# A change to a kernel

A Trainium2 kernel in Tile. Each change is traced through the code before it is run; then its result is given, and at the end why.

## The inputs

From the reference program:

~~~python
kernel_name = 'mk_gnn_ffn_d2_gnn_r16_b8f389'
~~~

The reference program's inputs, by name, type and shape:

~~~text
x: float32 [3125, 256]
src: int32 [100000]
dst: int32 [100000]
edge_weight: float32 [100000]
L0_gnn_weight: float32 [5, 256, 256]
L0_gnn_w_ih: float32 [768, 256]
L0_gnn_w_hh: float32 [768, 256]
L0_gnn_b_ih: float32 [768]
L0_gnn_b_hh: float32 [768]
L0_ffn_W1: float32 [256, 1024]
L0_ffn_b1: float32 [1024]
L0_ffn_Wg: float32 [1024, 8]
L0_ffn_bg: float32 [8]
L0_ffn_Wd: float32 [8, 1024, 256]
L0_ffn_bd: float32 [8, 256]
L1_gnn_W: float32 [8, 256, 32]
L1_gnn_a: float32 [8, 160]
L1_ffn_gate_w: float32 [256, 16]
L1_ffn_gate_b: float32 [16]
L1_ffn_w1: float32 [16, 256, 512]
L1_ffn_b1: float32 [16, 512]
L1_ffn_w2: float32 [16, 512, 256]
L1_ffn_b2: float32 [16, 256]
L1_ffn_gamma: float32 [256]
L1_ffn_beta: float32 [256]
~~~

## The kernel

This version passes the check below. Parts that the changes do not touch are left out, as marked.

~~~python
from contextlib import ExitStack
import concourse.bass as bass
import concourse.tile as tile
from concourse import mybir
from concourse._compat import with_exitstack
F32 = mybir.dt.float32
F32R = mybir.dt.float32r
BF = mybir.dt.bfloat16
I32 = mybir.dt.int32
AF = mybir.ActivationFunctionType
ALU = mybir.AluOpType
AX = mybir.AxisListType
# ... lines 13 to 15 left out
P = 128
# ... lines 17 to 19 left out
NT = 25
NP = NT * P
# ... lines 22 to 24 left out
NCS = 832
# ... lines 26 to 38 left out
HID = 1024
# ... lines 40 to 46 left out
NI = 2 * NT
NS = MT1 * 2
EX = GEXP
def split(nc, hi, lo, v):
    nc.scalar.copy(hi, v)
    nc.vector.tensor_tensor(lo, v, hi.bitcast(F32), ALU.subtract)
# ... lines 53 to 79 left out
def tables(keep,tc,dram,src_c,dst_c,w_c,src_r,tab,rec,ident,loads,first,also):
# ... lines 81 to 92 left out
    before=cp.tile([P,P],F32,name="before")
    nc.vector.tensor_scalar(before,ti,0.0,None,op0=ALU.is_gt)
# ... lines 95 to 111 left out
    with tc.tile_pool(name="tp0",bufs=1) as tp:
# ... lines 113 to 147 left out
    wk=st.enter_context(tc.tile_pool(name="twk",bufs=2))
    pa=st.enter_context(tc.tile_pool(name="tpa",bufs=2,space=PSUM))
    ended=[]
    def adjacency():
        mk0=wk.tile([P,2],F32,name="mk0",bufs=1); nc.vector.memset(mk0,0.0)
# ... lines 153 to 158 left out
        def sums(k,same,nxt):
            b=k//8
            if k%8==0: B[b,"s"]=pa.tile([P,16,3],F32,name="sums")
            for i in range(2):
                ops=[(same[j][:,(2+i)*P:(3+i)*P],2*k+j) for j in range(i,2)]
                if nxt: ops+=[(nxt[j][:,i*P:(i+1)*P],2*k+2+j) for j in range(2)]
                for n,(l,c) in enumerate(ops):
                    nc.tensor.matmul(B[b,"s"][:,k%8*2+i],l,w3[:,c],start=(n==0),stop=(n==len(ops)-1))
        def scatter(b):
            nonlocal turn
            vals=wk.tile([P,16],F32,name="vals",bufs=NBT)
            nc.vector.tensor_reduce(vals,B.pop((b,"s")),AX.X,ALU.add)
            mk=B.pop((b,"m"))
            tt=wk.tile([P,16],F32,name="tt")
            v=lambda x: x.rearrange("p (w a) -> p w a",a=4)
            nc.vector.scalar_tensor_tensor(v(tt),v(mk),0.0,spare[:,None,:].to_broadcast([P,4,4]),op0=ALU.is_equal,op1=ALU.mult)
            idx=wk.tile([P,16],I32,name="idx",bufs=NBT)
# ... lines 176 to 190 left out
        for k in range(NC//2):
            if k%8==0: B[k//8,"m"]=wk.tile([P,16],F32,name="mk",bufs=3)
            mk=B[k//8,"m"][:,k%8*2:k%8*2+2]
            cnt=wk.tile([P,2],F32,name="cnt")
            same=[]
            for i in range(2):
                c=2*k+i; n=(3+i)*P
                t=wk.tile([P,n],BF,name=f"same{i}",bufs=3)
# ... lines 199 to 215 left out
    def onehots(pool,c0,n,na,hi):
        lo=pool.tile([P,n,P],BF,name="lo")
        if na:
# ... lines 219 to 221 left out
            nc.scalar.activation(lo[:,0:na],d,AF.Relu,bias=1.0,scale=-1.0)
        if na<n:
            nc.vector.tensor_tensor(lo[:,na:],niob[:,None,:].to_broadcast([P,n-na,P]),nlo[:,c0+na:c0+n,None].to_broadcast([P,n-na,P]),ALU.is_equal)
        if hi is not None:
            nc.vector.tensor_tensor(hi,iob[:,None,0:NT].to_broadcast([P,16,NT]),hib[:,c0:c0+16,None].to_broadcast([P,16,NT]),ALU.is_equal)
        return lo
    tot=pn.tile([P,NT],F32,name="num")
    base=cp.tile([P,NT],F32,name="base")
    def counts(first):
        with tc.tile_pool(name="tcn",bufs=3) as cn:
            ops=[]
            for c0 in range(0,NC,8):
                yield
                if c0%16==0: hi=cn.tile([P,16,NT],BF,name="hi")
                lo=onehots(cn,c0,8,5,None if c0%16 else hi)
                yield
                for a in ops: nc.tensor.matmul(*a[:3],start=(a[3]==0),stop=(a[3]==NC-1))
                ops=[(tot,lo[:,i],hi[:,c0%16+i],c0+i) for i in range(8)]
                next(first,None)
                yield
            for a in ops: nc.tensor.matmul(*a[:3],start=(a[3]==0),stop=(a[3]==NC-1))
            yield
    def bases():
        with tc.tile_pool(name="tb",bufs=1) as tb:
# ... lines 246 to 261 left out
    slot=cp.tile([P,NC],F32,name="slot")
    cnt2=cp.tile([P,NC],F32,name="cnt2")
    f=lambda t: t.rearrange("p n c -> p (n c)")
    def ranks(rk,p1,also):
        def lows(lo,c0,a,b):
            nc.vector.tensor_tensor(lo[:,a:b],niob[:,None,:].to_broadcast([P,b-a,P]),nlo[:,c0+a:c0+b,None].to_broadcast([P,b-a,P]),ALU.is_equal)
        def begin(b):
            c0=b*16
            lo=rk.tile([P,16,P],BF,name="lo"); hi=rk.tile([P,16,NT],BF,name="hi",bufs=3)
            d=rk.tile([P,RA,P],BF,name="d")
            for i in range(RA): nc.scalar.activation(d[:,i],iob,AF.Abs,bias=nlo[:,c0+i:c0+i+1])
            nc.scalar.activation(lo[:,0:RA],d,AF.Relu,bias=1.0,scale=-1.0)
            lows(lo,c0,RA,RA+3)
            yield
            nc.vector.tensor_tensor(hi,iob[:,None,0:NT].to_broadcast([P,16,NT]),hib[:,c0:c0+16,None].to_broadcast([P,16,NT]),ALU.is_equal)
            yield
            lows(lo,c0,RA+3,RA+6)
            yield
            lows(lo,c0,RA+6,16)
            yield
            num=pn.tile([P,16,NT],F32,name="num")
            for i in range(16): nc.tensor.matmul(num[:,i],lo[:,i],hi[:,i],start=True,stop=True)
            nc.scalar.copy(cnc[:,:,1:17].rearrange("p n c -> p c n"),num)
            nxt.append((lo,hi))
# ... lines 286 to 301 left out
        def finish(b,g,ct,hi):
            c0=b*16
            gm=rk.tile([P,16,NT],F32,name="gm",bufs=1)
            nc.vector.tensor_tensor(gm,g,hi,ALU.mult)
# ... lines 306 to 316 left out
        for b in range(NBT):
            c0=b*16
            lo,hi=nxt.pop(0)
# ... lines 320 to 323 left out
            def rank(q):
# ... lines 325 to 331 left out
                for i in range(4): nc.tensor.transpose(tp[:,i],lo[:,q*4+i],identb)
# ... lines 333 to 369 left out
            last=finish(b,g,ct,hi)
# ... lines 371 to 377 left out
    with tc.manual_schedule(engines={mybir.EngineType.PE,mybir.EngineType.DVE}):
        next(pairs,None)
        with gpr, tc.tile_pool(name="gprp",bufs=2,space=PSUM) as prp:
# ... lines 381 to 384 left out
        with tc.tile_pool(name="gno",bufs=2) as pre, tc.tile_pool(name="rwk",bufs=2) as rk, tc.tile_pool(name="tps",bufs=1,space=PSUM) as p1:
# ... lines 386 to 405 left out
class Gated:
# ... lines 407 to 462 left out
    def run(self,tab,order,x1,xn1):
# ... lines 464 to 492 left out
        def make_gates(l,c0,wd,pa):
# ... lines 494 to 504 left out
            def prod(o,ih,hh):
                ps=pp.tile([P,512],F32,name="pg",bufs=3)
                ops=[]
                for on,w,v in ((hh,whh,S["hh"]),(ih,V,S["ag"])):
                    if on: ops+=[(w[a],v[b],k) for k in range(KF) for a,b in ((0,0),(0,1),(1,0))]
                for n,(w,v,k) in enumerate(ops):
                    nc.tensor.matmul(ps[:,0:wd],w[:,k,o*P:(o+1)*P],v[:,k,0:wd],start=(n==0),stop=(n==len(ops)-1))
# ... lines 512 to 568 left out
        live=[]
# ... lines 570 to 580 left out
                    at=ga.tile([P,TB,512],F32R,name="at",bufs=3)[:,0:nb,0:wd]
# ... lines 582 to 614 left out
        self.before=pool.tile([P,P],BF,name=f"be{name}")
        nc.vector.tensor_scalar(self.before,ti,0.0,None,op0=ALU.is_gt)
# ... lines 617 to 630 left out
        at=fw.tile([P,8,E],F32,name="at")[:,0:n]
# ... lines 632 to 693 left out
def ffn0(tc,xn,W1,b1,Wg,bg,Wd,bd,yt,pall,ident,down,dram,beside):
# ... lines 695 to 697 left out
    hd=dram.tile([NP,HID],F32,name="hd")
    xn3=xn.rearrange("(t p) d -> p t d",p=P)
    hd3=hd.rearrange("(t p) d -> p t d",p=P)
    Wdh=fp.tile([P,GEXP,KH,D],F32R,name="Wdh"); Wdl=fp.tile([P,GEXP,KH,D],F32R,name="Wdl")
    with tc.tile_pool(name="f1c",bufs=1,reuse_waits="tile") as fc:
# ... lines 703 to 708 left out
      with tc.tile_pool(name="f1",bufs=2,reuse_waits="tile") as fw, tc.tile_pool(name="f1p",bufs=2,space=PSUM,reuse_waits="tile") as pp:
# ... lines 710 to 808 left out
    with tc.tile_pool(name="f2a",bufs=1,reuse_waits="tile") as fa, tc.tile_pool(name="f2ap",bufs=1,space=PSUM,reuse_waits="tile") as pp:
# ... lines 810 to 815 left out
    with tc.tile_pool(name="f2",bufs=2,reuse_waits="tile") as fw, tc.tile_pool(name="f2p",bufs=2,space=PSUM,reuse_waits="tile") as pp:
        aside=beside()
        def rows(m):
            hr=fw.tile([P,HID],F32,name="hr",bufs=4)
            nc.gpsimd.indirect_dma_start(out=hr,out_offset=None,in_=hd[:,:],in_offset=bass.IndirectOffsetOnAxis(ap=idg[:,m:m+1],axis=0))
# ... lines 821 to 831 left out
            py=pp.tile([P,D],F32,name="py")
# ... lines 833 to 847 left out
class Nodes:
# ... lines 849 to 852 left out
    def setup(self):
        tc,nc=self.tc,self.tc.nc
        with tc.tile_pool(name="np0",bufs=1,reuse_waits="tile") as pool:
# ... lines 856 to 875 left out
    def run(self,x1,yt,ysc,pall,x2,tab_d,hs_hi,hs_lo,ident):
# ... lines 877 to 879 left out
        with tc.tile_pool(name="n1",bufs=2,reuse_waits="tile") as fw, tc.tile_pool(name="n1p",bufs=3,space=PSUM,reuse_waits="tile") as pp:
# ... lines 881 to 931 left out
BC = 16
NB = NCS // BC
GB = BC // 2
RD = ()
HY = (1, 3)
class Edges:
    def __init__(self,tc,pool,dram,g1_a):
# ... lines 939 to 953 left out
        self.c0r=cp.tile([1,NB],F32,name="c0r")
# ... lines 955 to 971 left out
    def setup(self,keep,rec,recw,ident):
# ... lines 973 to 976 left out
        rsl=dram.tile([NB,P,P],F32,name="rsl")
        esl=dram.tile([NB,P,P],F32,name="esl")
        cfl=dram.tile([NCS],F32,name="cfl")
        cbl=dram.tile([NCS],F32,name="cbl")
        ohl=dram.tile([NB,2,P],F32,name="ohl")
        self.til,self.lol,self.rsl,self.esl,self.cfl,self.cbl,self.ohl=til,lol,rsl,esl,cfl,cbl,ohl
        with tc.tile_pool(name="ep",bufs=1,reuse_waits="tile") as ep, tc.tile_pool(name="epp",bufs=2,space=PSUM,reuse_waits="tile") as epp:
            rc=ep.tile([P,NCS],I32,name="rc")
            q=nc.sync.dma_start(rc,rec.rearrange("(p c) t -> p (c t)",p=P))
            for j in recw: tc.add_manual_dep(q.ins,j.name,SYNC(),reason="the edges by source")
            yield
            srf=ep.tile([P,NCS],F32,name="srf")
            self.dsti=keep.tile([P,NCS],I32,name="dsti"); self.lof=keep.tile([P,NCS],F32,name="lof")
            nc.vector.tensor_single_scalar(self.dsti,rc,(1<<SH)-1,op=ALU.bitwise_and)
            lof=self.lof
            self.sources(rc,srf,lof)
            edge=ep.tile([1,P],F32,name="edge_"); nc.vector.memset(edge,-5.0)
            nc.sync.dma_start(lin[None,0:P],edge)
            nc.sync.dma_start(lin[None,NSL+P:NSL+2*P],edge)
            for dst,srct,off in ((lin,srf,P),(lol,lof,0)):
                for b in range(0,NCS,P):
                    n=min(P,NCS-b)
                    ps=epp.tile([P,P],F32,name="tp0")
                    nc.tensor.transpose(ps[0:n,:],srct[:,b:b+n],ident)
                    rw=ep.tile([P,P],BF if dst is lol else F32,name="rwl" if dst is lol else "rw",bufs=3)
                    nc.scalar.copy(rw[0:n,:],ps[0:n,:])
                    nc.sync.dma_start(dst[off+b*P:off+(b+n)*P].rearrange("(a b) -> a b",b=P),rw[0:n,:])
                    yield
        with tc.tile_pool(name="eq",bufs=1,reuse_waits="tile") as ep:
            Q=104; S8=NCS//Q
            cur=ep.tile([Q,S8,P],F32,name="cur")
            nc.sync.dma_start(cur,lin[P:P+NSL].rearrange("(q s p) -> q s p",s=S8,p=P))
            for shift,lt,ct in ((-1,rsl,cfl),(1,esl,cbl)):
                oth=ep.tile([Q,S8,P],F32,name="oth")
                nc.sync.dma_start(oth,lin[P+shift:P+shift+NSL].rearrange("(q s p) -> q s p",s=S8,p=P))
                f=oth
                nc.vector.tensor_tensor(f,cur,oth,ALU.not_equal)
                nc.vector.tensor_scalar_mul(f,f,-BIG)
                lv=lt.rearrange("b (j q h) p -> j q b h p",j=4,q=4)
                for s8 in range(S8):
                    for hf in range(2):
                        nc.sync.dma_start(lv[s8%4,hf*2+s8//4],f[hf::2,s8,None,:].to_broadcast([NB,HEADS,P]))
                    yield
                m=ep.tile([Q,S8],F32,name="m_",bufs=2)
                nc.vector.tensor_reduce(m,f,AX.X,ALU.min)
                nc.sync.dma_start(ct.rearrange("(q s) -> q s",s=S8),m)
            lastb=ep.tile([NB,1],BF,name="lastb"); lastc=ep.tile([NB,1],F32,name="lastc")
            nc.sync.dma_start(lastb,lol.rearrange("(b s) -> b s",b=NB)[:,BC*P-1:BC*P])
            nc.vector.tensor_copy(lastc,lastb)
            oh2=ep.tile([NB,2,P],F32,name="oh2")
            nc.vector.tensor_scalar(oh2[:,0],iota_r[0:NB],lastc,None,op0=ALU.is_equal)
            nc.vector.tensor_scalar(oh2[:,1],iota_r[0:NB],lastc,None,op0=ALU.not_equal)
            nc.sync.dma_start(ohl[:,:,:],oh2)
            nc.sync.dma_start(c0r,rsl[:,0,0:1].rearrange("b s -> s b"))
            nc.vector.tensor_scalar(c0r,c0r,0.0,None,op0=ALU.is_equal)
            tf=ep.tile([1,NG],F32,name="tf")
            nc.sync.dma_start(tf,lin[P:P+NSL].rearrange("(g s) -> g s",s=2*P)[:,0:1].rearrange("g s -> s g"))
            nc.vector.tensor_scalar_min(tf,tf,float(NP-1))
            tid=ep.tile([1,NG],I32,name='tid'); nc.vector.tensor_copy(tid,tf)
            nc.vector.tensor_single_scalar(tid,tid,7,op=ALU.logical_shift_right)
            nc.sync.dma_start(til[:,:],tid)
    def sources(self,rc,srf,lof):
        nc=self.tc.nc
        nc.vector.tensor_single_scalar(rc,rc,SH,op=ALU.logical_shift_right)
        nc.vector.tensor_copy(srf,rc)
        nc.vector.tensor_single_scalar(rc,rc,127,op=ALU.bitwise_and)
        nc.vector.tensor_copy(lof,rc)
        neg=rc.bitcast(F32)
        nc.vector.tensor_scalar(neg,srf,float(NP),-1000.0,op0=ALU.is_ge,op1=ALU.mult)
        nc.vector.tensor_add(lof,lof,neg)
    def run(self,rec,tab_d,hs_hi,hs_lo,acc,ident):
        tc,nc,iota_p,iota_r,ones,wa,c0r=self.tc,self.tc.nc,self.iota_p,self.iota_r,self.ones,self.wa,self.c0r
        til,lol,rsl,esl,cfl,cbl,ohl=self.til,self.lol,self.rsl,self.esl,self.cfl,self.cbl,self.ohl
        st=ExitStack()
        cp=st.enter_context(tc.tile_pool(name="ec",bufs=1,reuse_waits="tile"))
        dsti,lof=self.dsti,self.lof
        hdp=st.enter_context(tc.tile_pool(name="hdp",bufs=11,reuse_waits="tile"))
        wk=st.enter_context(tc.tile_pool(name="wk",bufs=2,reuse_waits="tile"))
        ps_h=st.enter_context(tc.tile_pool(name="ps_h",bufs=2,space=PSUM,reuse_waits="tile"))
        ps_t=st.enter_context(tc.tile_pool(name="ps_t",bufs=1,space=PSUM,reuse_waits="tile"))
        ps_a=st.enter_context(tc.tile_pool(name="ps_a",bufs=1,space=PSUM,reuse_waits="tile"))
# ... lines 1058 to 1063 stand in the diff
        perm=lambda ap: ap.rearrange("o (j q h) -> o h q j",j=4,q=4)
        hqj=lambda ap: ap.rearrange("o h (q j) -> o h q j",q=4)
        def loads(k):
            b=blk[k]={"hd":[],"lt":[],"ohT":[],"oh":[],"ab":{},"df":{},"v":{}}
            for nm,l in (("rs",rsl),("es",esl)):
                t=wk.tile([P,P],F32,name=nm,bufs=3)
                nc.sync.dma_start(t,l[k])
                b[nm]=t
            b["cf"]=wk.tile([1,HEADS,17],F32,name="cf",bufs=3)
            b["cb"]=wk.tile([1,HEADS,17],F32,name="cb",bufs=3)
            nc.vector.memset(b["cf"][:,:,0],-BIG)
            nc.vector.memset(b["cb"][:,:,16],-BIG)
            nc.sync.dma_start(b["cf"][:,:,1:17],cfl[None,None,k*BC:(k+1)*BC].to_broadcast([1,HEADS,BC]))
            nc.sync.dma_start(b["cb"][:,:,0:16],cbl[None,None,k*BC:(k+1)*BC].to_broadcast([1,HEADS,BC]))
            b["tid"]=wk.tile([1,GB],I32,name="tid_",bufs=4)
            nc.sync.dma_start(b["tid"],til[:,k*GB:(k+1)*GB])
            if k:
                b["oh1"]=wk.tile([1,2,P],F32,name="oh1",bufs=3)
                nc.sync.dma_start(b["oh1"],ohl[k-1:k])
            b["l32"]=wk.tile([P,4,4,HEADS],F32,name="l32")
        def gathers(k,s):
            b=blk[k]
            t=hdp.tile([P,QC,R],F32,name="hd")
            for c in range(QC):
                nc.gpsimd.indirect_dma_start(out=t[:,c],out_offset=None,in_=tab_d[:,:],
                    in_offset=bass.IndirectOffsetOnAxis(ap=dsti[:,k*BC+s*QC+c:k*BC+s*QC+c+1],axis=0))
            b["hd"].append(t)
            lt=wk.tile([P,QC*P],BF,name="loT",bufs=4)
            nc.sync.dma_start(lt,lol[None,(k*BC+s*QC)*P:(k*BC+(s+1)*QC)*P].to_broadcast([P,QC*P]))
            b["lt"].append(lt)
        def rows(k,s):
            b=blk[k]
            o=wk.tile([P,QC*P],F32R,name="ohT",bufs=4)
            lt=b["lt"][s]
            if s in RD:
                nc.vector.tensor_scalar(o,lt,iota_p[:,0:1],None,op0=ALU.is_equal)
            else:
                nc.scalar.activation(lt,lt,AF.Abs,bias=self.niota_p)
                nc.scalar.activation(o,lt,AF.Relu,bias=1.0,scale=-1.0)
            b["ohT"].append(o)
        def a_id(k,g):
            blk[k]["v"][g]=nc.tensor.value_load(blk[k]["tid"][0:1,g:g+1],min_val=0,max_val=NT-1)
        def a_hs(k,g):
            b=blk[k]; s,gl=divmod(g,2)
            v=b["v"].pop(g)
            hp=ps_h.tile([P,2,512],F32,name="hp")
            for c in range(2):
                l=b["ohT"][s][:,(gl*2+c)*P:(gl*2+c+1)*P]
                nc.tensor.matmul(hp[:,c,0:R],l,hs_hi[:,bass.ds(v,1)].rearrange("p a r -> p (a r)"),start=True,stop=False)
                nc.tensor.matmul(hp[:,c,0:R],l,hs_lo[:,bass.ds(v,1)].rearrange("p a r -> p (a r)"),start=False,stop=True)
            b["hp",g]=hp
        def a_df(k,g):
            b=blk[k]; s,gl=divmod(g,2); hp=b.pop(("hp",g))
            df=b["df"][g]=wk.tile([P,2,R],F32,name="df",bufs=3)
            nc.vector.tensor_tensor(df,b["hd"][s][:,gl*2:gl*2+2],hp[:,:,0:R],ALU.subtract)
        def a_t(k,g):
            b=blk[k]; df=b["df"].pop(g); s,gl=divmod(g,2)
            dT=ps_t.tile([P,2,2,P],F32,name="dT")
            for c in range(2):
                for half in range(2):
                    nc.tensor.transpose(dT[:,half,c],df[:,c,half*P:(half+1)*P],ident)
            ab=b["ab"][g]=wk.tile([P,2,2,2,P],F32,name="ab",bufs=3)
            nc.scalar.activation(ab[:,0],dT,AF.Abs)
            nc.scalar.activation(ab[:,1],dT,AF.Square)
            nc.scalar.copy(b["l32"][:,gl*2:gl*2+2,s],df[:,:,D:R])
        def a_red(k,q):
            b=blk[k]
            if q==0: b["al"]=ps_a.tile([P,P],F32,name="al")
            al=b["al"]
            for kind in range(2):
                for half in range(2):
                    for j in range(4):
                        ab=b["ab"][q*2+j//2]
                        nc.tensor.matmul(al[32*j:32*j+32,:],wa[:,kind,half,q],ab[:,kind,half,j%2],
                            start=(q==0 and kind==0 and half==0),stop=False,tile_position=(0,32*j),skip_group_check=True)
        def maxima(k):
            b=blk[k]; al=b["al"]
            rv=lambda t: t.rearrange("o h c -> o (h c)")[:,::-1]
            fl=lambda t: t.rearrange("o h c -> o (h c)")
            for j in range(4):
                nc.tensor.matmul(al[32*j:32*j+32,:],b["l32"][:,j].rearrange("p q h -> p (q h)"),ident,start=False,stop=True,
                    tile_position=(0,32*j),skip_group_check=True)
            yield
            t=wk.tile([P,P],F32,name="t02")
            nc.scalar.activation(t,al,AF.Copy,scale=0.2)
            yield
            alpha=wk.tile([P,P],F32,name="alpha")
            nc.vector.tensor_tensor(alpha,t,al,ALU.max)
            mf=wk.tile([P,P],F32,name="mf")
            nc.vector.tensor_tensor_scan(mf,b["rs"],alpha,-BIG,op0=ALU.add,op1=ALU.max)
            yield
            m=ps_m.tile([P,512],F32,name="pm")
            nc.tensor.matmul(m[0:1,0:P],mf[:,P-1:P],ident,start=True,stop=True)
            yield
            d1=wk.tile([1,HEADS,17],F32,name="d1")
            nc.scalar.copy(hqj(d1[:,:,1:17]),perm(m[0:1,0:P]))
            nc.scalar.copy(d1[:,:,0],(blk[k-1]["S"] if k else carry0)[:,:,16])
            yield
            S=b["S"]=wk.tile([1,HEADS,17],F32,name="S",bufs=3)
            nc.vector.tensor_tensor_scan(fl(S),fl(b["cf"]),fl(d1),-BIG,op0=ALU.add,op1=ALU.max)
            yield
            r=wk.tile([1,P],F32,name="rowm")
            nc.scalar.copy(perm(r),hqj(S[:,:,0:16]))
            yield
            nc.tensor.matmul(m[:,128:129],r,ones[:,0:1],start=True,stop=True)
            yield
            mf2=wk.tile([P,P],F32,name="mf2")
            nc.vector.tensor_tensor_scan(mf2,b["rs"],alpha,m[:,128:129],op0=ALU.add,op1=ALU.max)
            mb=wk.tile([P,P],F32,name="mb")
            nc.vector.tensor_tensor_scan(mb[:,::-1],b["es"][:,::-1],mf2[:,::-1],-BIG,op0=ALU.add,op1=ALU.max)
            yield
            nc.tensor.matmul(m[0:1,256:256+P],mb[:,0:1],ident,start=True,stop=True)
            yield
            d2=wk.tile([1,HEADS,17],F32,name="d2")
            nc.gpsimd.memset(d2[:,:,16],-BIG)
            nc.scalar.copy(hqj(d2[:,:,0:16]),perm(m[0:1,256:256+P]))
            yield
            U=wk.tile([1,HEADS,17],F32,name="U")
            nc.vector.tensor_tensor_scan(rv(U),rv(b["cb"]),rv(d2),-BIG,op0=ALU.add,op1=ALU.max)
            if k:
                fr=wk.tile([1,HEADS],F32,name="fr")
                nc.vector.tensor_sub(fr,S[:,:,0],U[:,:,0])
            yield
            r=wk.tile([1,P],F32,name="rowm")
            nc.scalar.copy(perm(r),hqj(U[:,:,1:17]))
            if k: nc.scalar.activation(fr,fr,AF.Exp,scale=c0r[:,k:k+1])
            yield
            nc.tensor.matmul(m[:,129:130],r,ones[:,0:1],start=True,stop=True)
            yield
            mm=wk.tile([P,P],F32,name="mm")
            nc.vector.tensor_tensor_scan(mm[:,::-1],b["es"][:,::-1],mf2[:,::-1],m[:,129:130],op0=ALU.add,op1=ALU.max)
            nc.vector.tensor_sub(mm,alpha,mm)
            yield
            ew=wk.tile([P,P],F32,name="ew")
            nc.scalar.activation(ew,mm,AF.Exp)
            yield
            if k:
                nc.tensor.matmul(m[:,136:144],b["oh1"][:,0],fr,start=True,stop=False)
                nc.tensor.matmul(m[:,136:144],b["oh1"][:,1],ones,start=False,stop=True)
            nc.tensor.transpose(m[:,384:512],ew,ident)
            yield
            for q in range(4):
                nc.scalar.copy(b["hd"][q][:,:,D:R],m[:,384:512].rearrange("p (j q h) -> p q j h",j=4,q=4)[:,q])
            if k:
                b["sc"]=wk.tile([P,HEADS],F32,name="sc")
                nc.scalar.copy(b["sc"],m[:,136:144])
            yield
        def c_id(k,g):
            blk[k]["u",g]=nc.vector.value_load(blk[k]["tid"][0:1,g:g+1],min_val=0,max_val=NT-1)
        def c_start(k):
            if k:
                u=blk[k-1]["u",GB-1]
                a=acc[:,bass.ds(u,1),0:D].rearrange("p a (h o) -> p (a h) o",o=HD)
                nc.vector.tensor_tensor(a,a,blk[k]["sc"][:,:,None].to_broadcast([P,HEADS,HD]),ALU.mult)
                a=acc[:,bass.ds(u,1),D:R].rearrange("p a h -> p (a h)")
                nc.vector.tensor_tensor(a,a,blk[k]["sc"],ALU.mult)
        def c_oh(k,s):
            c0=k*BC+s*QC
            o=[wk.tile([P,2,P],ty,name=f"ohs{i}",bufs=1) for i,ty in ((0,F32),(1,F32R))] if s in HY else [wk.tile([P,QC,P],F32,name="ohs",bufs=1)]
# ... lines 1223 to 1228 stand in the diff
            h=blk[k]["hd"][s]
# ... lines 1230 to 1247 stand in the diff
            b=blk[k]; u=b["u",g]
            a=acc[:,bass.ds(u,1)].rearrange("p a r -> p (a r)")
            nc.vector.tensor_tensor(a,a,b["ag"],ALU.add)
        LAG=2*GB
        def at(f,t,n=GB):
            if 0<=t<NB*n: f(*divmod(t,n))
        with tc.manual_schedule(engines={mybir.EngineType.PE,mybir.EngineType.DVE,mybir.EngineType.Activation}):
            part=iter(())
            for t in range(NB*GB+LAG+1):
                k,g=divmod(t,GB); q=t//2
                if t==0:
                    loads(0); loads(1)
                    for i in range(2): at(gathers,i,4)
                    rows(0,0); rows(0,1); a_id(0,0); a_id(0,1); a_hs(0,0)
                elif g==0 and k+1<NB: loads(k+1)
                if t%2==0: at(gathers,q+2,4)
                c=t-LAG
                next(part,None)
                at(c_id,c)
                at(a_df,t)
                at(c_add,c-1)
                if c>=0 and g==0 and c<NB*GB: c_start(c//GB)
                next(part,None)
                if c%2==0: at(c_hi,c//2,4)
                at(a_t,t-1)
                if t%2 and t>=3: at(a_red,q-1,4)
                at(a_id,t+2)
                at(a_hs,t+1)
                at(c_mm,c)
                if g==1 and 0<k<=NB: part=maxima(k-1)
                next(part,None)
                if t%2: at(rows,q+2,4)
                if c%2: at(c_w,c//2+1,4)
                else:
                    at(c_oh,c//2+1,4); at(c_lo,c//2,4)
        st.close()
def ffn1(ctx,tc,x3,xn,y0,gw,gb,w1,b1,w2,b2,gamma,beta,out,ident,down,dram):
    nc=tc.nc
    st=ExitStack()
    fp=st.enter_context(tc.tile_pool(name="qp",bufs=1,reuse_waits="tile"))
    xnd=dram.tile([NP,D],F32,name="xnd"); xnd3=xnd.rearrange("(t p) d -> p t d",p=P)
    yt=dram.tile([2*NP+MT1*TS,D],F32,name="yt1"); yt3=yt[0:2*NP,:].rearrange("(k t p) d -> p k t d",p=P,k=2)
    gam=fp.tile([P,D],F32,name="gam"); bet=fp.tile([P,D],F32,name="bet")
    nc.scalar.dma_start(gam,gamma[None,:].to_broadcast([P,D])); nc.scalar.dma_start(bet,beta[None,:].to_broadcast([P,D]))
    gs=fp.tile([P,2,NT],F32,name="gs")
    b1s=fp.tile([P,MT1,KM],F32,name="b1s")
    idg=fp.tile([P,NS],I32,name="idg1"); idy=fp.tile([P,NS],I32,name="idy1")
    eid=fp.tile([P,MT1],I32,name="eid1")
    for t0 in range(0,NT,5): nc.scalar.dma_start(xnd3[:,t0:t0+5],xn[:,t0:t0+5])
    fc=st.enter_context(tc.tile_pool(name="qc",bufs=1,reuse_waits="tile"))
    with tc.tile_pool(name="qw",bufs=2,reuse_waits="tile") as fw:
        gwt=fc.tile([P,KF,32],F32,name="gwt"); nc.vector.memset(gwt,0.0); nc.scalar.dma_start(gwt[:,:,0:MEXP],gw.rearrange("(k p) f -> p k f",p=P))
        gbb=fc.tile([P,MEXP],F32,name="gbb"); nc.scalar.dma_start(gbb,gb[None,:].to_broadcast([P,MEXP]))
        b2t=fc.tile([MEXP,D],F32,name="b2t"); nc.scalar.dma_start(b2t,b2)
        b1r=fc.tile([MEXP,MF],F32,name="b1r"); nc.scalar.dma_start(b1r,b1)
        ti=fc.tile([P,P],I32,name="ti1"); nc.gpsimd.iota(ti,pattern=[[1,P]],base=0,channel_multiplier=-1)
        before=fc.tile([P,P],BF,name="be1"); nc.vector.tensor_scalar(before,ti,0.0,None,op0=ALU.is_gt)
        ones=fc.tile([P,P],BF,name="on1"); nc.vector.memset(ones,1.0)
        ri=fc.tile([P,P],I32,name="ri1"); nc.gpsimd.iota(ri,pattern=[[1,P]],base=0,channel_multiplier=0)
        iof=fc.tile([P,P],F32,name="iof"); nc.vector.tensor_copy(iof,ri)
        pi=fc.tile([P,NI],I32,name="pi1"); nc.gpsimd.iota(pi,pattern=[[P,NI]],base=1,channel_multiplier=1)
        ipi=fc.tile([P,1],I32,name="ipi"); nc.gpsimd.iota(ipi,pattern=[[0,1]],base=0,channel_multiplier=1)
        iop=fc.tile([P,1],F32,name="iop"); nc.vector.tensor_copy(iop,ipi)
        pick=fc.tile([P,NI],F32,name="pick"); nc.vector.tensor_copy(pick,pi)
        si=fw.tile([P,NS],I32,name="si1",bufs=1); nc.gpsimd.iota(si,pattern=[[P,NS]],base=2*NP+1,channel_multiplier=1)
        spare=fw.tile([P,NS],F32,name="spare1",bufs=1); nc.vector.tensor_copy(spare,si)
        with tc.tile_pool(name="qp1",bufs=2,space=PSUM,reuse_waits="tile") as pp:
            bc=[P,NT,MEXP]
            lg=fw.tile(bc,F32,name="lg",bufs=1)
            for runs in ([(0,4),(4,4),(8,4),(12,4)],[(16,3),(19,3),(22,3)]):
                n0=runs[0][1]; R=32*len(runs)
                pl=pp.tile([P,4*P],F32,name="pl",bufs=1)
                xTs=[]
                for t0,n in runs:
                    xT=fw.tile([P,KF,4*P],F32,name="xT",bufs=4)
                    for k in range(KF):
                        ps=pp.tile([P,4*P],F32,name="tp")
                        for i in range(n): nc.tensor.transpose(ps[:,i*P:(i+1)*P],xn[:,t0+i,k*P:(k+1)*P],ident)
                        if k: nc.vector.tensor_copy(xT[:,k,0:n*P],ps[:,0:n*P])
                        else: nc.scalar.copy(xT[:,k,0:n*P],ps[:,0:n*P])
# ... lines 1328 to 1373 left out
            hi=fw.tile([P,NI],F32,name="hi",bufs=1); lo=fw.tile([P,NI],F32,name="lo1",bufs=1)
            nc.vector.tensor_copy(hi,hi_i); nc.vector.tensor_copy(lo,sli)
            pid=pp.tile([P,NS],F32,name="pl",bufs=1)
            for c0 in range(0,NI,10):
                ol=fw.tile([P,10,P],F32,name="ol"); orr=fw.tile([P,10,NS],F32,name="orr")
                nc.vector.tensor_tensor(ol,iof[:,None,:].to_broadcast([P,10,P]),lo[:,c0:c0+10,None].to_broadcast([P,10,P]),ALU.is_equal)
                nc.vector.tensor_tensor(orr,iof[:,None,0:NS].to_broadcast([P,10,NS]),hi[:,c0:c0+10,None].to_broadcast([P,10,NS]),ALU.is_equal)
# ... lines 1381 to 1402 left out
    with tc.tile_pool(name="q2",bufs=2,reuse_waits="tile") as fw, tc.tile_pool(name="q2p",bufs=2,space=PSUM,reuse_waits="tile") as pp:
# ... lines 1404 to 1451 left out
            py=pp.tile([P,2,D],F32,name="py")
# ... lines 1453 to 1468 left out
    with tc.tile_pool(name="q3",bufs=2,reuse_waits="tile") as fw:
# ... lines 1470 to 1503 left out
):
    nc=tc.nc
    ctx.enter_context(nc.allow_non_contiguous_dma(reason="weights by feature tile"))
    dram=ctx.enter_context(tc.tile_pool(name="dram",bufs=1,space=DRAM))
# ... lines 1508 to 1537 left out
    with tc.tile_pool(name="hs_",bufs=1,reuse_waits="tile") as hp:
# ... lines 1539 to 1545 left out
    with tc.tile_pool(name="x3w",bufs=2,reuse_waits="tile") as fw:
# ... lines 1547 to 1601 left out
~~~

## The check

Each version is built for the chip and then run in the instruction-level simulator with its race detector on. The run must end, and the outputs must be finite and agree with the reference within bounds. A version can fail by a data race, a semaphore race, a deadlock, NaN or inf, wrong values, a read of memory that it has not written, or a refusal by the build. The simulator fills memory that was never written with NaN and refuses most reads of bytes that still belong to an earlier tile. Tile gives a tile its slot at its first write; tiles of one tag take their slots in the order in which the code first writes them, while other ready work may be reordered; a deadlock over slots is found when the kernel is built.

## Change 1, to the kernel above

~~~diff
--- before.py
+++ after.py
@@ -1058,6 +1058,7 @@
         ps_g=st.enter_context(tc.tile_pool(name="ps_g",bufs=1,space=PSUM,reuse_waits="tile"))
         ps_m=st.enter_context(tc.tile_pool(name="ps_m",bufs=1,space=PSUM,reuse_waits="tile"))
         QC=4
+        two=lambda k,s: s in HY and k<NB-2
         nc.gpsimd.memset(acc,0.0)
         carry0=cp.tile([1,HEADS,17],F32,name="carry0"); nc.vector.memset(carry0,-BIG)
         blk={}
@@ -1223,6 +1224,7 @@
             n=QC//len(o)
             for i,t in enumerate(o):
                 nc.vector.tensor_tensor(t,iota_r[:,None,:].to_broadcast([P,n,P]),lof[:,c0+n*i:c0+n*i+n,None].to_broadcast([P,n,P]),ALU.is_equal)
+            if s in HY and not two(k,s): o[1]=o[1].bitcast(F32)
             if s not in HY: o=[o[0][:,0:2],o[0][:,2:4]]
             blk[k]["oh"].append(o)
         def c_w(k,s):
@@ -1230,18 +1232,18 @@
             f=h[:,:,0:D].rearrange("p c (h o) -> p c h o",o=HD)
             nc.vector.tensor_tensor(f,f,h[:,:,D:R,None].to_broadcast([P,QC,HEADS,HD]),ALU.mult)
         def c_hi(k,s):
-            if s not in HY: return
+            if not two(k,s): return
             b=blk[k]
             b["hi"]=wk.tile([P,2,R],F32R,name="whi"); b["lo"]=wk.tile([P,2,R],F32R,name="wlo",bufs=1)
             nc.scalar.copy(b["hi"],b["hd"][s][:,2:4])
         def c_lo(k,s):
-            if s not in HY: return
+            if not two(k,s): return
             b=blk[k]
             nc.vector.tensor_tensor(b["lo"],b["hd"][s][:,2:4],b["hi"].bitcast(F32),ALU.subtract)
         def c_mm(k,g):
             b=blk[k]; s,gl=divmod(g,2)
             ag=b["ag"]=ps_g.tile([P,R],F32,name="ag")
-            ops=[(c,v) for c in range(2) for v in ((b["hi"][:,c],b["lo"][:,c]) if gl and s in HY else (b["hd"][s][:,2*gl+c],))]
+            ops=[(c,v) for c in range(2) for v in ((b["hi"][:,c],b["lo"][:,c]) if gl and two(k,s) else (b["hd"][s][:,2*gl+c],))]
             for n,(c,v) in enumerate(ops):
                 nc.tensor.matmul(ag,b["oh"][s][gl][:,c],v,start=(n==0),stop=(n==len(ops)-1))
         def c_add(k,g):
~~~

### Trace

1. The diff in order.
 - Hunk 1 adds `two=lambda k,s: s in HY and k<NB-2`, pure Python.
 - Hunk 2, in `c_oh`, replaces `o[1]` by `o[1].bitcast(F32)` for s in HY with `two` false. It touches tag `ohs1`.
 - Hunk 3 makes `c_hi` and `c_lo` return unless `two(k,s)`, so tags `whi` and `wlo` and one ScalarE and one VectorE instruction drop out for those blocks. It also changes the `c_mm` choice of moving operand between `hi`/`lo` and `hd`.

2. Numbers. `NB=NCS//BC` is 832//16 = 52, so `two` is false for k=50 and 51 whatever s is, and equals `s in HY` for k=0..49. `GB` is 8, `LAG` is 16. `two` is defined before the helper functions are called, and no later printed line of `run` rebinds that name.

3. First and middle trips. For k=0, s=1, `two` is true: `c_hi` writes `whi`, `c_lo` writes `wlo`, and `c_mm` with gl=1 emits four operations with F32R operands against the F32R `ohs1`. For s=0, `two` is false and so is `s in HY`; `c_mm` takes `hd`. Block 49 behaves the same. Nothing differs there from the old code.

4. Last trips, k=50, s=1. Do the matmul operand dtypes agree? `o` is `[ohs0 F32, ohs1 F32R]`, each [P,2,P]. The loop `for i,t in enumerate(o)` writes both tiles before the bitcast line, with n=2, so chunks c0..c0+1 and c0+2..c0+3 land in them. Then `o[1]` becomes an F32 view, and `if s not in HY` is skipped. `c_mm` at gl=1 pairs `b["oh"][1][1][:,c]` (F32) with `b["hd"][1][:,2+c]` (F32). Both are F32, the same pairing that gl=0 makes with `ohs0`. The operands agree.

5. Is the view sound? Element size stays 4 bytes, so shape [P,2,P] stands and `[:,c]` is [P,P]. `b["hi"].bitcast(F32)` in `c_lo` shows a bitcast tile keeping its three dimensions, matched against `hd[s][:,2:4]`. The bytes are 0.0 or 1.0 from `is_equal`, exact under any narrowing of F32R, so reading them as F32 gives a correct one-hot.

6. Does any stale `hi` or `lo` get read? For k=50, `blk[50]` has no such keys, and the conditional evaluates `(b["hi"]...)` only when `gl and two(k,s)` holds. All three gates use the same `two(k,s)` with the same divmod arguments, so no KeyError and no old tile.

7. Is the value right? Formerly hi+lo reproduced `hd[:,2:4]`; now the direct F32 product supplies it. `hd` columns 0:D are scaled by `c_w`, called at odd c with `c//2+1`, one pair of ticks before `c_mm` for that s; columns D:R come from the last copies in `maxima`. The gl=0 chunks of this tile depend on the same two writers. `start=(n==0)` and `stop` on n=1 form one two-matmul group into `ag`, matching the first-in-group flag the Trainium skill requires for an accumulation chain. The sum is finite and correct.

8. Slots of `hd`. The last reader of an HY tile moves from `c_mm` gl=0 and `c_lo` at even c to `c_mm` gl=1 at c+1. Could a gather of the 11-slot tag be written earlier in the order than that read and close a cycle? k=50, s=1 is tile 201; its slot would next go to tile 212, but gathers stop at 207 (`t<NB*n` = 208). No reuse exists.

9. Slots of `ohs1`, bufs=1. Tile k=50,s=1 is read by `c_mm` at c=403 and rewritten by `c_oh(50,3)` when c//2+1=203, at c=404. The read precedes the rewrite in program order, PE to VectorE, and Tile's release waits on the accessors. The bitcast read is tracked as a read of that tile, as the VectorE read of `whi` through its bitcast must be for `whi` to rotate. `whi` and `wlo` simply end at k=49, and unneeded releases leave no waiter.

10. Removed instructions. The ScalarE copy and the VectorE subtract carried the path hd → hi/lo → PE. Now PE reads `hd` directly, and Tile adds the wait on `c_w` (VectorE) and the `maxima` copies (ScalarE), both issued earlier. No PSUM bank use changes: `ag` remains one `[P,R]` tile.

11. Forecast: the riskiest new access is the F32 view of `ohs1` feeding PE for blocks 50 and 51; it closes because `c_oh` writes it fully before the view is taken, and `hd` has the matching F32 type. No fault was found, so a pass is expected; the residual risk is a builder rule on that view.

Verdict before the run: it passes the check (chance of passing: 92 in 100).

### Result

The version passed the check.

## Why change 1 passed

A near version deadlocked:

~~~text
DeadlockException: Deadlock detected!
Tile ohs_67547 (needed by I-67548, InstTensorTensor from kernel.py::1226) is waiting for a slot of tag 'ohs' (without tag= or offset=, a tile's tag is its name) of pool 'wk' (bufs=1); all of that tag's slots are held by ohs_67468.
Tile ag_67575 (needed by I-67576, InstMatmult from kernel.py::1247) is waiting for a slot of tag 'ag' (without tag= or offset=, a tile's tag is its name) of pool 'ps_g' (bufs=1); all of that tag's slots are held by ag_67544.
If the tiles on a line above must be live at the same time, raise bufs= for their tag or give some of them another tag.
  line 1599, in kernel: with tile.TileContext(nc) as tc:
~~~

From that version to this one:

~~~diff
--- before.py
+++ after.py
@@ -1221,9 +1221,10 @@
         def c_oh(k,s):
             c0=k*BC+s*QC
-            o=[wk.tile([P,2,P],ty,name=f"ohs{i}",bufs=1) for i,ty in ((0,F32),(1,F32R))] if two(k,s) else [wk.tile([P,QC,P],F32,name="ohs",bufs=1)]
+            o=[wk.tile([P,2,P],ty,name=f"ohs{i}",bufs=1) for i,ty in ((0,F32),(1,F32R))] if s in HY else [wk.tile([P,QC,P],F32,name="ohs",bufs=1)]
             n=QC//len(o)
             for i,t in enumerate(o):
                 nc.vector.tensor_tensor(t,iota_r[:,None,:].to_broadcast([P,n,P]),lof[:,c0+n*i:c0+n*i+n,None].to_broadcast([P,n,P]),ALU.is_equal)
-            if len(o)==1: o=[o[0][:,0:2],o[0][:,2:4]]
+            if s in HY and not two(k,s): o[1]=o[1].bitcast(F32)
+            if s not in HY: o=[o[0][:,0:2],o[0][:,2:4]]
             blk[k]["oh"].append(o)
         def c_w(k,s):
~~~

The fragile place is the one-slot tag choice in `c_oh`. At even c the loop runs `c_mm` for gl=0, then `c_oh(k,s+1)`; `c_mm` for gl=1 comes at c+1 and still reads the old one-hot. So, with these tags and `ag` at one slot each and this manual order, neighbouring values of s must use different tags.

The unchanged line `... if s in HY else ...`, with `HY = (1, 3)`, gives that alternation in every block: `ohs`, then `ohs0`/`ohs1`, then `ohs` again. By c=402, where `c_oh(50,2)` rewrites `ohs`, its last reader at c=401 is already ahead of it. The changed type comes only from `o[1]=o[1].bitcast(F32)`, which takes no new tile.

The near version chose by `two(k,s)`, so blocks 50 and 51 used `ohs` for every s. At c=400, the first place where two neighbouring values of s share `ohs`, `c_oh(50,1)` (I-67548) waits for `ohs_67468`, which `c_mm` at c=401 must still read. That `c_mm`, whose first matmul is I-67576, waits for `ag_67544`. Its release needs the `c_add` for c=400, issued on VectorE at c=401, behind the blocked write in the manual order. The message gives both slot waits; the `c_add` link comes from the code. The single-slot rule is the message's, and the order is the code's.

The trace in hindsight. Step 9 decided most of it: c=403 as last read and c=404 as rewrite of `ohs1` recount correctly. It did not examine the `ohs` alternation or the `ag` to `c_add` link, which make up the near version's cycle.

Step 6 is false in "the same divmod arguments": `c_hi` and `c_lo` use `divmod(c//2,4)`, while `c_mm` uses `divmod(c,8)` and then `divmod(g,2)`; the resulting k and s agree. Step 7 is loose in "one pair of ticks before `c_mm` for that s": `c_w(50,1)` runs at c=401, in the pair before, so the first `c_mm` at c=402 is one tick later and the gl=1 one at c=403 is two. Step 1 undercounts in "one ScalarE and one VectorE instruction": s=1 and s=3 each lose one of each, so two of each drop out per block and four of each over blocks 50 and 51.

The pass settles step 11's doubt that the builder might reject the F32 view, and is consistent with step 9's account of slot release. No chip run is shown.

To carry over. When a type choice is switched off for some blocks, check that one-slot tags still alternate where the next tile is written before the last read of the old one, and follow any second one-slot tag whose release sits behind that write on the same manually ordered engine.
